# A change to a kernel

A Trainium2 kernel in raw Bass. Each change is traced through the code before it is run; then its result is given, and at the end why.

## The inputs

From the reference program:

~~~python
kernel_name = 'mk_decoder_preln_d2_seqx_r4_0ae1ba'
~~~

The reference program's inputs, by name, type and shape:

~~~text
x: float32 [2, 1024, 256]
ctx_1024: float32 [2, 77, 256]
mask_BxS2_bf0: bool [2, 77]
L0_attn_norm_w: float32 [256]
L0_attn_W_in: float32 [1024, 256]
L0_attn_conv_w: float32 [512, 1, 4]
L0_attn_conv_b: float32 [512]
L0_attn_W_x: float32 [192, 512]
L0_attn_W_dt: float32 [512, 64]
L0_attn_b_dt: float32 [512]
L0_attn_A_log: float32 [512, 64]
L0_attn_Dp: float32 [512]
L0_attn_W_out: float32 [256, 512]
L0_xattn_W_q: float32 [256, 256]
L0_xattn_W_k: float32 [256, 256]
L0_xattn_W_v: float32 [256, 256]
L0_xattn_W_o: float32 [256, 256]
L0_ffn_ln1_w: float32 [256]
L0_ffn_ln1_b: float32 [256]
L0_ffn_ln2_w: float32 [256]
L0_ffn_ln2_b: float32 [256]
L0_ffn_conv_w: float32 [256, 1, 3]
L0_ffn_attn_w: float32 [256, 768]
L0_ffn_proj_w: float32 [256, 256]
L0_ffn_router_w: float32 [256, 4]
L0_ffn_expert_wv: float32 [4, 256, 2048]
L0_ffn_expert_proj: float32 [4, 1024, 256]
L1_attn_w_qkv: float32 [768, 256]
L1_attn_w_proj: float32 [256, 256]
L1_attn_b_proj: float32 [256]
L1_xattn_W: float32 [256, 256]
L1_xattn_b: float32 [256]
L1_ffn_W1: float32 [1024, 256]
L1_ffn_b1: float32 [1024]
L1_ffn_W2: float32 [256, 1024]
L1_ffn_b2: float32 [256]
~~~

## The kernel

This version passes the check below. Parts that the changes do not touch are left out, as marked.

~~~python
import math
from contextlib import ExitStack
import concourse.bass as bass
from concourse import mybir
F32 = mybir.dt.float32
BF16 = mybir.dt.bfloat16
I32 = mybir.dt.int32
ALU = mybir.AluOpType
ACT = mybir.ActivationFunctionType
AX = mybir.AxisListType
P = 128
B, T, D = 2, 1024, 256
N = B * T
C = D // P
W = 512
NCH = N // W
CPB = T // W
DI, DS, DC, DR = 512, 64, 4, 64
CI = DI // P
PAIR = 2
DB = P // PAIR
G, NB = DS // PAIR, DI // DB
QT = W // P
H, DK = 16, 16
S2 = 77
E_, FF = 4, 1024
# ... lines 27 to 30 left out
NEG = -1e30
# ... lines 32 to 35 left out
class Signal:
    def __init__(self, sem):
        self.sem, self.base = sem, 0
    def at(self, k):
        return self.base + k
    def passed(self, k):
        self.base += k
class Core:
    def __init__(self, nc, ctx):
        self.nc, self.ctx, self.signals, self.names = nc, ctx, {}, 0
    def sb(self, name, shape, dt=F32, ctx=None):
        self.names += 1
        return (ctx or self.ctx).enter_context(self.nc.sbuf_tensor(f"{name}_{self.names}", shape, dt))
    def sig(self, name):
        if name not in self.signals:
            self.signals[name] = Signal(self.ctx.enter_context(self.nc.semaphore(name)))
        return self.signals[name]
# ... lines 53 to 55 left out
def load(k, pairs):
    moved = k.sig("moved")
    with k.nc.Block() as block:
        @block.sync
        def _(sp):
            for dst, src in pairs:
                sp.dma_start(dst, src).then_inc(moved.sem, 16)
            sp.wait_ge(moved.sem, moved.at(16 * len(pairs)))
    moved.passed(16 * len(pairs))
def norm(k, src, dst, centre=True, eps=EPS, weight=None, bias=None, loads=(), later=(), later_in=None, fills=(),
         tiles=(), beside=(), out=None, arrives=None):
    nc, ps = k.nc, k.ps
# ... lines 68 to 74 left out
    with ExitStack() as ctx:
# ... lines 76 to 87 left out
        if loads:
            moved = k.sig("moved")
            @block.sync
            def _(sp):
                for to, source in loads:
                    sp.dma_start(to, source).then_inc(moved.sem, 16)
                for to, source in later:
                    sp.dma_start(to, source).then_inc(later_in.sem, 16)
# ... lines 96 to 103 left out
        def _(pe):
# ... lines 105 to 116 left out
            def means_of_arrived(c):
                pe.wait_ge(arrives.added.sem, arrives.added.at((arriving.index(c) + 1) * C))
# ... lines 119 to 146 left out
            for n, t in enumerate(tiles):
# ... lines 148 to 164 left out
                if t.needs is not None:
                    pe.wait_ge(taken[tiles[t.needs].engine].sem, taken[tiles[t.needs].engine].at(count[t.needs]))
                multiply(pe, ps, t, n % 8).then_inc(summed.sem, 1)
        @block.vector
        def _(dve):
# ... lines 170 to 173 left out
            def invert(c):
                dve.wait_ge(var_ready.sem, var_ready.at(c + 1))
                dve.wait_ge(root_squared.sem, root_squared.at(c + 1))
                dve.scalar_tensor_tensor(rstd[:, c, :], ps[:, VAR + c, :], float(eps), r0sq[:, c, :],
                                         ALU.add, ALU.mult).then_inc(newton.sem, 1)
                dve.wait_ge(newton.sem, newton.at(c + 1))
                dve.wait_ge(halved.sem, halved.at(c + 1))
                dve.scalar_tensor_tensor(rstd[:, c, :], rstd[:, c, :], 3.0, r0[:, c, :], ALU.subtract, ALU.mult)\
                   .then_inc(rstd_ready.sem, 1)
# ... lines 183 to 185 left out
                                  ALU.mult).then_inc(scaled_dve.sem, 1)
            def finish(c):
                invert(c)
                if c >= BY_POOL:
                    scale(c)
# ... lines 191 to 196 stand in the diff
                        centre_chunk(c)
                    if c >= 2:
                        finish(c - 2)
            elif len(arriving) == NCH:
                for c in range(NCH):
                    arrives.add(dve, c)
# ... lines 203 to 220 left out
        def _(act):
# ... lines 222 to 225 left out
            def root(c):
# ... lines 227 to 233 left out
            def affine_chunk(c):
                if c < BY_POOL:
                    act.wait_ge(scaled.sem, scaled.at(c + 1))
                else:
                    act.wait_ge(scaled_dve.sem, scaled_dve.at(c - BY_POOL + 1))
                for b in range(C):
                    x = dst[:, b, c * W:(c + 1) * W]
# ... lines 241 to 246 stand in the diff
                        square(c)
                    for c in pair:
                        root(c)
            else:
                for c in range(NCH + 1):
                    if c < NCH:
                        square(c)
                    if c:
                        root(c - 1)
# ... lines 256 to 294 left out
def norm_twice(k, src, once, twice, weight, bias, loads):
    nc, ps = k.nc, k.ps
# ... lines 297 to 302 left out
    with ExitStack() as ctx:
# ... lines 304 to 365 left out
        def _(dve):
# ... lines 367 to 370 left out
            def invert(c):
                dve.wait_ge(var_ready.sem, var_ready.at(c + 1))
                dve.wait_ge(root_squared.sem, root_squared.at(c + 1))
                for j, eps in enumerate((EPS, EPS_TWICE)):
                    dve.scalar_tensor_tensor(rstd[:, c, j, :], ps[:, VAR + c, :], float(eps), r0sq[:, c, j, :],
                                             ALU.add, ALU.mult).then_inc(newton.sem, 1)
                dve.wait_ge(newton.sem, newton.at(2 * c + 2))
                dve.scalar_tensor_tensor(rstd[:, c, :, :], rstd[:, c, :, :], 3.0, r0[:, c, :, :],
                                         ALU.subtract, ALU.mult).then_inc(rstd_ready.sem, 1)
# ... lines 380 to 413 left out
class Gathered:
    chunks, by_pool = tuple(range(NCH)), 0
    def __init__(self, k, rows):
        self.k, self.rows = k, rows
        self.here = [k.sig(f"gathered{h}") for h in range(NCH)]
        self.turned, self.added = k.sig("turned"), k.sig("added")
    def fetch(self, pool):
        for t in range(N // P):
# ... lines 422 to 427 stand in the diff
            for m in range(C):
                mm = pe.transpose(self.k.ps[:, c + NCH * m, t * P:(t + 1) * P],
                                  self.rows[:, c * (W // P) + t, m * P:(m + 1) * P], self.k.ident[:])
        mm.then_inc(self.turned.sem, 1)
    def add(self, dve, c):
        dve.wait_ge(self.turned.sem, self.turned.at(c + 1))
        for m in range(C):
            x = self.k.X[:, m, c * W:(c + 1) * W]
            dve.tensor_tensor(x, x, self.k.ps[:, c + NCH * m, :], ALU.add).then_inc(self.added.sem, 1)
    def passed(self):
        for s in self.here:
            s.passed(16 * W // P)
        self.turned.passed(NCH)
        self.added.passed(NCH * C)
class Projected:
    by_pool = NCH // 2
    def __init__(self, k, chunks, products):
        self.k, self.chunks, self.products = k, chunks, products
# ... lines 446 to 451 stand in the diff
            for i, (lhs, rhs) in enumerate(prods):
                mm = pe.matmul(self.k.ps[:, c + NCH * m, :], lhs, rhs, start=(i == 0), stop=(i == len(prods) - 1))
            mm.then_inc(self.turned.sem, 1)
    def add(self, dve, c):
        for m in range(C):
            x = self.k.X[:, m, c * W:(c + 1) * W]
            dve.wait_ge(self.turned.sem, self.turned.at(self.chunks.index(c) * C + m + 1))
            dve.tensor_tensor(x, x, self.k.ps[:, c + NCH * m, :], ALU.add).then_inc(self.added.sem, 1)
# ... lines 460 to 465 stand in the diff
        self.products, self.engine, self.take, self.rows, self.cols = products, engine, take, rows, cols
        self.copies, self.chunk, self.after, self.needs, self.completes = copies, chunk, after, needs, completes
def signals_taken(k):
    return {"act": k.sig("taken_act"), "dve": k.sig("taken_dve")}
def takes_of(tiles):
# ... lines 471 to 476 left out
def multiply(pe, ps, t, bank):
    for i, (lhs, rhs) in enumerate(t.products):
        mm = pe.matmul(ps[0:t.rows, bank, 0:t.cols], lhs, rhs, start=(i == 0), stop=(i == len(t.products) - 1))
    return mm
def take_tiles(eng, name, k, tiles, beside=()):
    summed, taken, went_by = k.sig("summed"), k.sig("taken_" + name), k.sig("went_by")
    own, went = 0, 0
    for n, t in enumerate(tiles):
# ... lines 485 to 489 left out
        t.take(eng, k.ps[0:t.rows, n % 8, 0:t.cols]).then_inc(taken.sem, 1)
        own += 1
        while went < len(beside) and beside[went][0] <= n:
            if went:
                eng.wait_ge(went_by.sem, went_by.at(went))
            if beside[went][1]:
                eng.wait_ge(taken.sem, taken.at(own))
            beside[went][2](eng).then_inc(went_by.sem, 1)
            went += 1
class Pending:
    def __init__(self, fetch, invert, normalise, late, tiles, needs, attended, pairs, fetches, by_dma):
# ... lines 501 to 506 stand in the diff
    if pending:
        tiles = tiles + pending.tiles
    summed = k.sig("summed")
    taken = {"act": k.sig("taken_act"), "dve": k.sig("taken_dve")}
    followed, went_by = k.sig("followed"), k.sig("went_by")
# ... lines 512 to 516 left out
    base = 0
    if pending and pending.fetch is None:
        base, banks = 4, 4
    with nc.Block() as block:
        @block.tensor
        def _(pe):
            for n, t in enumerate(tiles):
# ... lines 524 to 528 left out
                if n >= own:
                    pe.wait_ge(pending.attended.sem, pending.attended.at(2 * pending.needs[n - own]))
                if t.needs is not None:
                    pe.wait_ge(taken[tiles[t.needs].engine].sem, taken[tiles[t.needs].engine].at(count[t.needs]))
# ... lines 533 to 536 left out
        def take_all(eng, name):
            for n, t in enumerate(tiles):
# ... lines 539 to 545 left out
                if t.engine == name:
                    eng.wait_ge(summed.sem, summed.at(n + 1))
                    t.take(eng, ps[0:t.rows, base + n % banks, 0:t.cols]).then_inc(taken[name].sem, 1)
# ... lines 549 to 556 left out
        def _(dve):
            for n, step in enumerate(beside):
# ... lines 559 to 561 left out
            if beside:
                dve.wait_ge(went_by.sem, went_by.at(len(beside)))
            take_all(dve, "dve")
        if pending and pending.fetch is not None:
            @block.sync
            def _(sp):
                pending.fetch(sp)
    summed.passed(len(tiles))
    went_by.passed(len(beside))
    followed.passed(sum(len(t.copies) for t in tiles))
# ... lines 572 to 583 stand in the diff
    return lambda eng, bank: eng.tensor_copy(dst, bank)
def steps(k, name, ops):
    chain = k.sig(name)
    with k.nc.Block() as block:
        def run(eng, mine):
# ... lines 589 to 604 left out
def opening(k, a, XN, rms_w, loads):
    nc, ps, X = k.nc, k.ps, k.X
# ... lines 607 to 613 left out
    scaled, scaled_dve, added = k.sig("scaled"), k.sig("scaled_dve"), k.sig("added")
# ... lines 615 to 622 left out
    with ExitStack() as ctx:
# ... lines 624 to 676 left out
        def _(act):
# ... lines 678 to 680 left out
            def root(c):
# ... lines 682 to 718 left out
        def _(dve):
# ... lines 720 to 723 left out
            def invert(c):
                dve.wait_ge(root_squared.sem, root_squared.at(c + 1))
                dve.scalar_tensor_tensor(rstd[:, c, :], ps[:, VAR + c, :], EPS, r0sq[:, c, :], ALU.add, ALU.mult)\
                   .then_inc(newton.sem, 1)
                dve.wait_ge(newton.sem, newton.at(c + 1))
                dve.wait_ge(halved.sem, halved.at(c + 1))
                dve.scalar_tensor_tensor(rstd[:, c, :], rstd[:, c, :], 3.0, r0[:, c, :], ALU.subtract, ALU.mult)\
                   .then_inc(rstd_ready.sem, 1)
# ... lines 732 to 743 left out
            def weigh(c):
                dve.wait_ge(rstd_ready2.sem, rstd_ready2.at(c + 1))
                dve.wait_ge(added.sem, added.at(c + 1))
# ... lines 747 to 755 left out
            for f, (root, _) in enumerate(LOG1P_PAIRS):
                dve.memset(k.roots[:, f:f + 1], root).then_inc(set_up.sem, 1)
# ... lines 758 to 778 left out
        def _(pool):
# ... lines 780 to 783 left out
            for c in range(NCH):
                wait_scaled(pool, c)
                pool.tensor_tensor(chunk(X, c), chunk(X, c), chunk(XN, c), ALU.add).then_inc(added.sem, 1)
# ... lines 787 to 800 left out
def mamba(k, a, zs, w_out):
    X = k.X
    with ExitStack() as ctx:
        room = [k.sb(n, [P, QT, NB, PAIR, DB], ctx=ctx) for n in ("dbu_even", "dbu_odd")]
        flat = [r[:, :, :, :, :].rearrange("p a b c d -> p (a b c d)") for r in room]
        XN = flat[0].rearrange("p (c n) -> p c n", c=C)
        vec = k.sb("mamba_vec", [P, CI, DC + 3], ctx=ctx)
# ... lines 808 to 815 left out
def scan_weights(a, flat):
    sizes = (C * 2 * DI, CI * (DR + 2 * DS), DI)
    at = [sum(sizes[:n]) for n in range(4)]
# ... lines 819 to 840 left out
def scan_inputs(k, b, flat, xn, w, vec, A, diag, zs, earlier, du_t, b_t, near, first_dbu, ctx):
    nc, ps = k.nc, k.ps
# ... lines 843 to 850 left out
    PAIRS, ROOM = len(LOG1P_PAIRS), 3
# ... lines 852 to 867 left out
        ("B", 1, range(1)), ("du", 0, range(QT)), ("z", 1, range(CI)), ("du", 1, range(QT))) for m in tiles]
    index = {t: n for n, t in enumerate(order)}
    def by_dve(tile):
        return tile[0] in ("C", "out") or tile[0] == "du" and tile[1] == 1
# ... lines 872 to 879 left out
    def bank(tile):
# ... lines 881 to 903 left out
    with nc.Block() as block:
        @block.tensor
        def _(pe):
            if b:
                pe.wait_ge(again.sem, again.at(16 * 4))
            for n, (kind, h, m) in enumerate(order):
# ... lines 910 to 935 left out
                else:
                    o, rows = (DR + DS, DS) if kind == "C" else (0, P)
# ... lines 938 to 944 left out
        def _(act):
            def take(kind, h, m, dst, func, source=None, **kw):
                tile = (kind, h, m)
                act.wait_ge(summed.sem, summed.at(index[tile] + 1))
                act.activation(dst, bank(tile) if source is None else source, func, **kw).then_inc(taken.sem, 1)
# ... lines 950 to 956 left out
            def take_b(h):
                turned = bank(("B", h, 0)).rearrange("p (t n) -> p t n", t=QT)
                take("B", h, 0, b_t[:, h * QT:(h + 1) * QT, :], ACT.Copy, source=turned[:, :, DR:P])
            def magnitude_of(h, m):
                act.wait_ge(summed.sem, summed.at(index["delta", h, m] + 1))
# ... lines 962 to 965 left out
            def silu_u(h, m):
                act.wait_ge(convolved.sem, convolved.at(h * CI + m + 1))
                x = u[:, m, h * W:(h + 1) * W]
                act.activation(x, x, ACT.Silu, bias=vec[:, m, DC:DC + 1]).then_inc(u_ready.sem, 1)
# ... lines 970 to 1036 left out
        def _(dve):
# ... lines 1038 to 1048 left out
            def take(tile, dst, rows=P):
                dve.wait_ge(summed.sem, summed.at(index[tile] + 1))
                dve.tensor_copy(dst, bank(tile)[0:rows, :]).then_inc(taken_dve.sem, 1)
# ... lines 1052 to 1055 left out
            def add_out(h):
                for m in range(OUT):
                    x = k.X[:, m, h * W:(h + 1) * W]
                    dve.wait_ge(summed.sem, summed.at(index["out", h, m] + 1))
                    dve.tensor_tensor(x, x, bank(("out", h, m)), ALU.add).then_inc(taken_dve.sem, 1)
# ... lines 1061 to 1097 left out
                sp.wait_ge(taken_dve.sem, taken_dve.at(take_no["C", h, 0]))
# ... lines 1099 to 1139 left out
def spread_delta(k, sp, b, h, to, here):
    rows = k.d_rows[b].rearrange("(b d) t -> d b t", d=DB)
    for n in range(PAIR):
        sp.dma_start(to[n * DB:(n + 1) * DB, :, :], rows[:, :, h * W:(h + 1) * W]).then_inc(here.sem, 16)
def scan(k, b, A, room, du_t, b_t, near, diag, zs, reload, ctx):
    nc, ps = k.nc, k.ps
# ... lines 1146 to 1157 left out
    decay, turned, scanned = k.sig("decay"), k.sig("dbu_turned"), k.sig("scanned")
# ... lines 1159 to 1166 left out
    def at(i, n):
        return slice(i + n, i + n + 1) if isinstance(i, int) else bass.ds(i + n, 1)
# ... lines 1169 to 1182 left out
    with nc.Block() as block:
        @block.sync
        def _(sp):
# ... lines 1186 to 1205 left out
            if reload:
                sp.wait_ge(turned.sem, turned.at(1 + CPB * LOOPS * UNITS))
# ... lines 1208 to 1225 left out
        def _(act):
            act.sem_inc(made.sem, 1)
            def body(q, i):
                for s in range(UNITS):
# ... lines 1230 to 1235 left out
                    for place in range(MADE_AT[blk - 1] if blk else 0, MADE_AT[blk]):
                        n, t = divmod(place, QT)
                        dbu = product(q, i, g, n, t)
                        if dbu:
                            if place == 0:
                                act.wait_ge(turned.sem, count(turned, q, i, UNITS, 1 + g * NB))
# ... lines 1242 to 1244 left out
        def _(dve):
# ... lines 1246 to 1251 left out
            def body(q, i):
                first = isinstance(i, int) and i == 0
                for s in range(UNITS):
# ... lines 1255 to 1265 left out
                    dve.wait_ge(turned.sem, count(turned, q, i, UNITS, 1 + s + 1))
# ... lines 1267 to 1272 left out
        def _(pe):
            pe.sem_inc(turned.sem, 1)
# ... lines 1275 to 1283 left out
            def turn(q, i, s):
                g, blk = divmod(s, NB)
                if blk == 0:
                    pe.wait_ge(made.sem, count(made, q, i, GB * SLICES, 1 + g * SLICES))
                pe.wait_ge(scanned.sem, count(scanned, q, i, UNITS, s + 1))
                for t in range(QT):
                    mm = pe.transpose(ps[:, DBU + s % RING, t * P:(t + 1) * P],
                                      room[g % 2][:, t, blk, :, :].rearrange("p n d -> p (n d)"), k.ident[:])
                mm.then_inc(turned.sem, 1)
# ... lines 1293 to 1315 left out
    turned.passed(STATES * UNITS + 1)
# ... lines 1317 to 1320 left out
    carried.passed(LOOPS * QUADS)
    skipped.passed(CPB)
    gated.passed(CPB * CI)
    u_here.passed(16 * CPB)
    far_here.passed(16 * PAIR)
# ... lines 1326 to 1332 stand in the diff
    OSB = 4
    krows = min(P, nk)
    for job in jobs:
        if not job.masked:
            job.qx = k.sb("qx", [P, 2, C, T], ctx=ctx)
# ... lines 1338 to 1344 stand in the diff
    fetched, attended, went_by = k.sig("fetched"), k.sig("attended"), k.sig("went_by")
    SLOTS = recip.shape[1]
# ... lines 1347 to 1352 stand in the diff
    def fetch_sums(queue, here, pair):
        e, qc, c = places[pair]
        cols = slice(qc * W, (qc + 1) * W)
        parts = k.o_rows[e, c, :, :, cols].rearrange("(j w) r t -> w j r t", w=2)
        queue.dma_start(jobs[e].q[:, c, cols], parts[0]).then_inc(here.sem, 16)
        queue.dma_start(recip[:, pair % SLOTS, :], parts[1]).then_inc(here.sem, 16)
    def normalise(dve, pair):
        e, qc, c = places[pair]
        x, inverse = jobs[e].q[:, c, qc * W:(qc + 1) * W], recip[:, pair % SLOTS, :]
        if pair < by_pool:
            here = fetched_pool[pair % SLOTS]
            dve.wait_ge(here.sem, here.at(32 * (pair // SLOTS + 1)))
        else:
            dve.wait_ge(fetched.sem, fetched.at(32))
        dve.reciprocal(inverse, inverse).then_inc(attended.sem, 1)
        dve.wait_ge(attended.sem, attended.at(2 * pair + 1))
        dve.tensor_tensor(x, x, inverse, ALU.mult).then_inc(attended.sem, 1)
    steps_of, ends = [], []
    for job in jobs:
# ... lines 1372 to 1380 left out
    with ExitStack() as c2:
        osb = k.sb("osb", [P, OSB, W], ctx=c2)
        block = c2.enter_context(nc.Block())
        @block.tensor
        def _(pe):
            def scores(s):
                job, qc, group, t, first, _, _ = steps_of[s]
                diag = causal and t * P >= qc * W
                c, par = divmod(group, 2)
                if s:
                    pe.wait_ge(weighed.sem, weighed.at(2 * s - 1))
                for j in range(4):
                    m = 2 * s + j // 2
                    rows = slice(32 * j, 32 * j + 32)
# ... lines 1395 to 1418 left out
                sums(s)
            if by_pe:
                pe.wait_ge(picks_made.sem, picks_made.at(6))
            for pair in range(by_dma, PAIRS):
                for par in range(2):
# ... lines 1424 to 1430 stand in the diff
            for m in range(2 * NS):
                first = steps_of[m // 2][4]
                act.wait_ge(score.sem, score.at(2 * m + 2))
                if m >= 4:
                    act.wait_ge(used.sem, used.at(m // 2 - 1))
                act.activation(prob[0:krows, m % 4, :, first:W],
                               ps[0:krows, 2 * (m % 3):2 * (m % 3) + 2, first:W], ACT.Exp).then_inc(weighed.sem, 1)
            if by_pe:
                act.activation(root[:, 0, 0:1], k.eps[:, 0:1], ACT.Abs_reciprocal_sqrt)
        @block.vector
        def _(dve):
            def by_halves(t):
                return t.rearrange("p (j w d) -> p j w d", w=2, d=DK)
            if by_pe:
                even, odd, ident = k.heads[:, 0:1], k.heads[:, 1:2], by_halves(k.ident[:])
                dve.tensor_scalar(pick[:, 0, 0, :], k.ident[:], even, None, ALU.mult).then_inc(picks_made.sem, 1)
                dve.tensor_scalar(pick[:, 1, 1, :], k.ident[:], odd, None, ALU.mult).then_inc(picks_made.sem, 1)
# ... lines 1448 to 1451 left out
            for n in range(NG):
                dve.wait_ge(used.sem, used.at(ends[n]))
                if n >= OSB:
                    dve.wait_ge(stored[n % OSB].sem, stored[n % OSB].at(16 * (n // OSB)))
                dve.tensor_copy(osb[:, n % OSB, :], ps[:, 6 + n % 2, :]).then_inc(copied.sem, 1)
                for step in range(2 * n, min(2 * n + 2, len(beside))):
                    if step:
                        dve.wait_ge(went_by.sem, went_by.at(step))
                    beside[step](dve).then_inc(went_by.sem, 1)
# ... lines 1461 to 1463 left out
        def _(pool):
            for pair in range(by_pool):
                for n in (2 * pair, 2 * pair + 1):
                    pool.wait_ge(stored[n % OSB].sem, stored[n % OSB].at(16 * (n // OSB + 1)))
                if pair >= SLOTS:
                    pool.wait_ge(attended.sem, attended.at(2 * (pair - SLOTS + 1)))
                fetch_sums(pool, fetched_pool[pair % SLOTS], pair)
        @block.sync
        def _(sp):
            for n in range(2 * by_dma):
                sp.wait_ge(copied.sem, copied.at(n + 1))
                c, par = divmod(n % GROUPS, 2)
                qc = n // GROUPS % CPB
                sp.dma_start(k.o_rows[n // GROUPS // CPB, c, :, par * DK:(par + 1) * DK, qc * W:(qc + 1) * W],
                             osb[:, n % OSB, :]).then_inc(stored[n % OSB].sem, 16)
            for s in range(OSB):
                sp.wait_ge(stored[s].sem, stored[s].at(16 * len(range(s, 2 * by_dma, OSB))))
# ... lines 1481 to 1488 left out
    picks_made.passed(6 if by_pe else 0)
    picked.passed(4 * by_pe)
    late = range(in_time[-1] + 1 if in_time else 0, PAIRS)
    inverted, refined = k.sig("inverted"), k.sig("refined")
    def wait_fetched(eng, pair):
        if pair < by_pool:
            here = fetched_pool[pair % SLOTS]
            eng.wait_ge(here.sem, here.at(32 * (pair // SLOTS + 1)))
        else:
            eng.wait_ge(fetched.sem, fetched.at(32))
    def invert_late(act):
        for n, pair in enumerate(late):
            if pair < by_dma:
# ... lines 1502 to 1508 stand in the diff
    def normalise_late(dve, until=PAIRS, since=0):
        for n, pair in enumerate(late):
            if not since <= pair < until:
                continue
            e, qc, c = places[pair]
            x, total, inverse = jobs[e].q[:, c, qc * W:(qc + 1) * W], recip[:, pair % SLOTS, :], root[:, n, :]
            unscaled, sums_in = x, total
# ... lines 1516 to 1522 stand in the diff
            dve.scalar_tensor_tensor(inverse, total, 2.0, inverse, ALU.subtract, ALU.mult).then_inc(refined.sem, 1)
            dve.wait_ge(refined.sem, refined.at(2 * n + 2))
            dve.scalar_tensor_tensor(x, unscaled, -1.0, inverse, ALU.mult, ALU.mult).then_inc(attended.sem, 2)
    tiles, needs = [], []
    for e, job in enumerate(jobs):
        for h in range(CPB):
            for m in range(C):
                prods = [(wo[:, c, m * P:(m + 1) * P], job.q[:, c, h * W:(h + 1) * W]) for c in range(C)]
                tiles.append(Tile(prods, "dve", add_bank(job.out[:, m, h * W:(h + 1) * W])))
                needs.append((e * CPB + h + 1) * C)
    fetches = [(fetched_pool[s], len(range(s, by_pool, SLOTS))) for s in range(SLOTS)]
    return Pending(None if by_pe else lambda sp: fetch_sums(sp, fetched, PAIRS - 1), invert_late, normalise_late,
                   len(late), tiles, needs, attended, PAIRS,
                   fetches, by_dma)
def maxima(k, jobs, nk, causal, prob, ctx):
    nc, ps = k.nc, k.ps
# ... lines 1539 to 1541 left out
    scored, maxed, turned, copied = k.sig("scored"), k.sig("maxed"), k.sig("turned"), k.sig("max_copied")
# ... lines 1543 to 1545 left out
    NJ = len(jobs)
# ... lines 1547 to 1558 left out
    with ExitStack() as c2:
        negmax = k.sb("negmax", [P, NJ, TILES, H], ctx=c2)
        far = k.sb("negmax_far", [P, NJ, TILES, H], ctx=c2)
        rows = k.sb("max_rows", [H, NJ, T], ctx=c2)
# ... lines 1563 to 1570 left out
        def _(pool):
# ... lines 1572 to 1574 left out
            for e, job in enumerate(jobs):
                pool.memset(job.vh[:], 1.0).then_inc(v_spread.sem, 1)
                pool.wait_ge(v_spread.sem, v_spread.at(5 * e + 1))
                for group in range(H // 4):
                    c, par = divmod(group, 2)
# ... lines 1580 to 1586 left out
        def _(pe):
            for f, (e, t, o, m, room, groups, masked) in enumerate(fills):
# ... lines 1589 to 1594 left out
                for n, group in enumerate(groups):
                    c, par = divmod(group, 2)
# ... lines 1597 to 1612 left out
            mm.then_inc(turned.sem, 1)
        @block.vector
        def _(dve):
# ... lines 1616 to 1631 left out
            dve.wait_ge(turned.sem, turned.at(1))
# ... lines 1633 to 1635 left out
        def _(sp):
            sp.wait_ge(copied.sem, copied.at(1))
            for e, job in enumerate(jobs):
                for group in range(H // 4):
                    c, par = divmod(group, 2)
# ... lines 1641 to 1656 left out
def cross(k, a, zs, w_out):
    X = k.X
    with ExitStack() as ctx:
# ... lines 1660 to 1662 left out
        recip = k.sb("recip", [P, B * CPB * C, W], ctx=ctx)
        root = k.sb("recip_root", [P, 4, W], ctx=ctx)
        jobs, tiles = [], []
        for b in range(B):
            kk = k.sb("kk", [P, C, S2], ctx=ctx)
            v = k.sb("v", [P, 1, D], ctx=ctx)
            jobs.append(Job(k.sb("q", [P, C, T], ctx=ctx)[:], kk[:], v, X[:, :, b * T:(b + 1) * T]))
        steps(k, "chain", [("dve", lambda e, job=job: e.memset(job.v[:], 0.0)) for job in jobs])
        for b, job in enumerate(jobs):
# ... lines 1672 to 1676 left out
        for b, job in enumerate(jobs):
            for m in range(C):
                prods = [(w[1][:, c, m * P:(m + 1) * P], cx[:, c, b * S2:(b + 1) * S2]) for c in range(C)]
                tiles.append(Tile(prods, "dve", dve_copy_to(job.kk[:, m, :]), cols=S2))
            prods = [(cx[:, c, b * S2:(b + 1) * S2], w[2][:, c, :]) for c in range(C)]
# ... lines 1682 to 1719 stand in the diff
        cross_one(k, a)
        feed_forward(k, a, w1, w2, out)
def taps(HN, hc, vec, b):
    ops = []
    for h in range(CPB):
        lo, hi = h * W, (h + 1) * W
        for c in range(C):
            x, y = HN[:, c, b * T:(b + 1) * T], hc[b][:, c, :]
            ops.append(lambda e, c=c, x=x, y=y, lo=lo, hi=hi: e.tensor_scalar(
                y[:, lo:hi], x[:, lo:hi], vec[:, c, 6:7], None, ALU.mult))
            for d in (1, 2):
                ops.append(lambda e, c=c, x=x, y=y, d=d, lo=max(lo, d), hi=hi: e.scalar_tensor_tensor(
                    y[:, lo:hi], x[:, lo - d:hi - d], vec[:, c, 6 - d:7 - d], y[:, lo:hi], ALU.mult, ALU.add))
    return ops
# ... lines 1734 to 1740 stand in the diff
    hc = hcs[b]
    PER_HALF = C * TAPS
    with ExitStack() as c2:
        crossed = k.sb("crossed_qk", [P, 2, C, W], ctx=c2)
        def rotate(x, y, cols):
            def take(e, bank):
                e.tensor_tensor(x, bank, rope[:, 0, cols], ALU.mult)
                return e.tensor_tensor(y, bank, rope[:, 1, cols], ALU.mult)
            return take
        def query(x, m, cols, par):
            return lambda e: e.activation(job.qx[:, par, m, cols], x, ACT.Copy, scale=k.heads[:, par:par + 1])
        def key(x, m, cols, par):
            return lambda e: e.activation(job.kx[:, par, m, cols], x, ACT.Identity, scale=k.heads[:, 2 + par:3 + par],
                                          bias=k.heads[:, 4 + par:5 + par])
        tiles = []
        for h in range(CPB):
            cols = slice(h * W, (h + 1) * W)
            first = len(tiles)
            for n, dst in enumerate((q, kk)):
# ... lines 1760 to 1765 left out
                tiles.append(Tile(prods, "act", copy_to(v[:, t, :]), cols=D, after=0 if b else PER_HALF * (h + 1)))
            for n, (dst, masked) in enumerate(((q, query), (kk, key))):
                for m in range(C):
                    x = dst[:, m, cols]
                    tiles.append(Tile([(swap[:], crossed[:, n, m, :])], "dve", add_bank(x), needs=first + n * C + m,
# ... lines 1771 to 1778 stand in the diff
    NT = TT + E_ - 1
    with ExitStack() as ctx:
        wv = k.sb("w_wv", [P, E_ * C * 2 * FF], ctx=ctx)
        wp = k.sb("w_down", [P, E_ * FT * D], ctx=ctx)
        wr = k.sb("w_router", [P, C, E_], ctx=ctx)
        before = k.sb("before", [P, P], ctx=ctx)
        counts = k.sb("tile_counts", [P, TT + NT + P], ctx=ctx)
        slot = k.slot
        slot_f = k.sb("slot_f", [P, TT], ctx=ctx)
        expert = k.sb("tile_expert", [1, NT + 1], I32, ctx=ctx)
        xs = k.xs.rearrange("(s p) d -> p s d", p=P)
        weights_in = k.sig("weights_in")
# ... lines 1791 to 1797 stand in the diff
        weights_in.passed(32)
def sort_tokens(k, X, H2, HN, wr, before, counts, rows, slot, slot_f, expert):
    nc, ps = k.nc, k.ps
    TT = N // P
    NT = TT + E_ - 1
    with ExitStack() as ctx:
        best = k.sb("best", [P, TT], ctx=ctx)
        free = k.sb("free", [P, TT], ctx=ctx)
        pick = k.sb("pick", [P, TT, E_], ctx=ctx)
# ... lines 1807 to 1814 left out
        logits_ready, picked, counted = k.sig("logits_ready"), k.sig("picked"), k.sig("counted")
        turned, rows_in, sorting, added = k.sig("turned"), k.sig("rows_in"), k.sig("sorting"), k.sig("added")
        logits = ps[:, 0, 0:TT * E_].rearrange("p (t e) -> p t e", e=E_)
        rank = ps[:, 1, 0:TT * E_].rearrange("p (t e) -> p e t", e=E_)
        total = ps[:, 1, TT * E_:2 * TT * E_].rearrange("p (t e) -> p e t", e=E_)
        steps_taken = 0
        with nc.Block() as block:
            @block.tensor
            def _(pe):
# ... lines 1824 to 1828 left out
                def turn(g):
                    if g >= 6:
                        pe.wait_ge(rows_in.sem, rows_in.at(g - 5))
                    for t in (2 * g, 2 * g + 1):
                        for c in range(C):
                            mm = pe.transpose(ps[:, 2 + g % 6, (t % 2) * D + c * P:(t % 2) * D + (c + 1) * P],
                                              HN[:, c, t * P:(t + 1) * P], k.ident[:])
                    mm.then_inc(turned.sem, 1)
# ... lines 1837 to 1843 left out
            def _(act):
                for g in range(TT // 2):
                    act.wait_ge(turned.sem, turned.at(g + 1))
# ... lines 1847 to 1849 left out
            def _(pool):
                pool.tensor_tensor(X[:], X[:], H2[:], ALU.add).then_inc(added.sem, 1)
                pool.wait_ge(added.sem, added.at(1))
# ... lines 1853 to 1900 left out
class Beat:
    def __init__(self, i, c):
        self.i, self.c = i, c
    def times(self, per, extra=0):
        return per * self.c + extra if self.i is None else self.i * (2 * per) + (per * self.c + extra)
    def wait(self, eng, signal, per, extra):
        if self.i is not None or per * self.c + extra > 0:
            eng.wait_ge(signal.sem, self.times(per, signal.base + extra))
    def next(self, n=1):
        return Beat(self.i, self.c + n)
def run_tiles(k, wv, wp, rows, slot, slot_f, places, expert, weights_in, NT, late, ctx):
    nc, ps = k.nc, k.ps
    FT = FF // P
# ... lines 1914 to 1927 left out
    pair, gated, hidden = k.sig("pair"), k.sig("gated"), k.sig("hidden")
# ... lines 1929 to 1941 left out
    with nc.Block() as block:
        @block.gpsimd
        def _(pool):
            for t in range(N // P):
                pool.indirect_dma_start(k.xs, bass.IndirectOffsetOnAxis(ap=slot[:, t:t + 1], axis=0),
                                        rows[:, t, :], None).then_inc(scattered.sem, 16)
        @block.sync
        def _(sp):
# ... lines 1950 to 1961 left out
            sp.wait_ge(scattered.sem, scattered.at(16 * (N // P)))
# ... lines 1963 to 1967 left out
            sp.wait_ge(late_in.sem, late_in.at(16 * len(late)))
        @block.tensor
        def _(pe):
# ... lines 1971 to 2026 left out
            pe.wait_ge(weights_in.sem, weights_in.at(32))
# ... lines 2028 to 2092 left out
def linear(k, w, wo, bias, same, w1, w2):
    nc, ps, X = k.nc, k.ps, k.X
    with ExitStack() as ctx:
# ... lines 2096 to 2100 left out
        tiles = []
        for h in range(NCH):
            for t in range(h * W // P, (h + 1) * W // P):
# ... lines 2104 to 2106 left out
                tiles.append(Tile([(x[c], w[:, c, 2 * D:3 * D]) for c in range(C)], "dve",
                                  lambda e, bank, t=t: e.tensor_copy(
# ... lines 2109 to 2118 left out
        beside = [(1, False, lambda e: e.tensor_reduce(s[:, 0:1], w1[:], AX.X, ALU.add, apply_absolute_value=True)),
                  (3, False, lambda e: e.tensor_reduce(s[:, 1:2], w2[:], AX.X, ALU.add, apply_absolute_value=True)),
                  (SCALE, True, lambda e: e.reciprocal(r[:], r[:]))]
        later = ternary_steps(w1[:], r[:, 0:1], space[:]) + ternary_steps(w2[:], r[:, 1:2], space[:])
        beside += [(SCALE + 2 * n, False, step) for n, step in enumerate(later)]
        norm(k, X, XN, fills=[(vt[:, :, :, P:P + 1], 1.0)], tiles=tiles, beside=beside,
             arrives=Gathered(k, o[:, :, :].rearrange("p c n -> p (c n)").rearrange("p (t d) -> p t d", d=D)))
# ... lines 2126 to 2132 left out
        tiles = []
# ... lines 2134 to 2139 left out
        r0 = k.sb("root", [P, 2, W], ctx=ctx)
        r0sq = k.sb("root_sq", [P, 2, W], ctx=ctx)
        recip = k.sb("recip", [P, 2, W], ctx=ctx)
        summed, root, root_sq = k.sig("lin_summed"), k.sig("lin_root"), k.sig("lin_root_sq")
        newton, attended = k.sig("lin_newton"), k.sig("lin_attended")
        projected, added = k.sig("lin_projected"), k.sig("lin_added")
        SUM, Z, OUT = 0, 2, 4
        NT = NCH * C
        with nc.Block() as block:
            @block.tensor
            def _(pe):
                def products(n):
                    h, c = divmod(n, C)
                    cols = slice(h * W, (h + 1) * W)
                    if n >= 2:
                        pe.wait_ge(attended.sem, attended.at(n - 1))
# ... lines 2156 to 2158 left out
                def project_out(h):
                    pe.wait_ge(attended.sem, attended.at((h + 1) * C))
                    if h >= 2:
                        pe.wait_ge(added.sem, added.at((h - 1) * C))
                    for m in range(C):
# ... lines 2164 to 2166 left out
                        mm.then_inc(projected.sem, 1)
# ... lines 2168 to 2194 left out
                def add(h):
                    for m in range(C):
                        x = X[:, m, h * W:(h + 1) * W]
                        dve.wait_ge(projected.sem, projected.at(h * C + m + 1))
                        dve.scalar_tensor_tensor(x, ps[:, OUT + (h % 2) * C + m, :], bias[:, m:m + 1], x,
                                                 ALU.add, ALU.add).then_inc(added.sem, 1)
# ... lines 2201 to 2208 left out
def cross_one(k, a):
    nc, ps, X = k.nc, k.ps, k.X
    G = W // P
    with ExitStack() as ctx:
# ... lines 2213 to 2221 left out
        total = k.sb("total", [P, NCH, G], ctx=ctx)
# ... lines 2223 to 2227 left out
        tiles = []
# ... lines 2229 to 2239 left out
        turned, copied, summed, added = k.sig("one_turned"), k.sig("one_copied"), k.sig("one_summed"), k.sig("one_added")
# ... lines 2241 to 2244 left out
        with nc.Block() as block:
            @block.tensor
            def _(pe):
# ... lines 2248 to 2255 left out
                def turn(h):
                    pe.wait_ge(weighed.sem, weighed.at(h + 1))
                    if h >= 2:
                        pe.wait_ge(copied.sem, copied.at(h - 1))
                    for g in range(G):
                        mm = pe.transpose(ps[0:S2, TURN + h % 2, g * P:(g + 1) * P], sc[:, h, g, :], k.ident[:])
                    mm.then_inc(turned.sem, 1)
# ... lines 2263 to 2312 left out
                def add(h):
                    for m in range(C):
                        x = X[:, m, h * W:(h + 1) * W]
                        dve.wait_ge(summed.sem, summed.at(h * C + m + 1))
                        dve.tensor_tensor(x, x, ps[:, 2 * (h % 2) + m, :], ALU.add).then_inc(added.sem, 1)
# ... lines 2318 to 2345 left out
def feed_forward(k, a, w1, w2, out):
    X = k.X
    FT = FF // P
# ... lines 2349 to 2353 left out
        tiles = []
# ... lines 2355 to 2380 left out
def build(nc, a, out, stages=None):
    ctx = ExitStack()
    with ctx:
        k = Core(nc, ctx)
        k.ps = ctx.enter_context(nc.psum_tensor("ps", [P, 8, W], F32))
# ... lines 2386 to 2392 left out
        k.d_rows = nc.dram_tensor("d_rows", (B, DI, T), F32).ap()
# ... lines 2394 to 2419 left out
def lay_out(i):
# ... lines 2421 to 2435 left out
    late = np.where(np.arange(P)[None, :] > np.arange(P)[:, None], NEG, 0.0).astype(np.float32)
# ... lines 2437 to 2447 left out
    wq, wk, wv = np.split(g["L0_ffn_attn_w"], 3, axis=1)
# ... lines 2449 to 2458 left out
    taps = g["L0_ffn_conv_w"]
# ... lines 2460 to 2491 left out
~~~

## The check

Each version is built for the chip and then run in the instruction-level simulator with its race detector on. The run must end, and the outputs must be finite and agree with the reference within bounds. A version can fail by a data race, a semaphore race, a deadlock, NaN or inf, wrong values, a read of memory that it has not written, or a refusal by the build. The simulator fills memory that was never written with NaN and refuses most reads of bytes that still belong to an earlier tile.

## Change 1, to the kernel above

~~~diff
--- before.py
+++ after.py
@@ -191,6 +191,8 @@
             def centre_arrived(c):
                 dve.wait_ge(arrives.added.sem, arrives.added.at((arriving.index(c) + 1) * C))
                 centre_chunk(c)
+            if arrives:
+                arrives.prepare_dve(dve)
             if not arrives:
                 for c in range(NCH + 2):
                     if centre and c < NCH:
@@ -241,6 +243,8 @@
                     act.activation(x, x, ACT.Identity, scale=weight[:, b:b + 1],
                                    bias=bias[:, b:b + 1] if bias is not None else 0.0).then_inc(normed.sem, 1)
             act.activation(first[:], k.eps[:, 0:1], ACT.Abs_reciprocal_sqrt).then_inc(root_ready.sem, 1)
+            if arrives:
+                arrives.prepare_act(act)
             if arrives and len(arriving) < NCH:
                 for pair in ((0, 1), (2, 3)):
                     for c in pair:
@@ -422,6 +426,10 @@
             pool.indirect_dma_start(self.rows[:, t, :], None, self.k.ys,
                                     bass.IndirectOffsetOnAxis(ap=self.k.slot[:, t:t + 1], axis=0))\
                 .then_inc(self.here[t * P // W].sem, 16)
+    def prepare_act(self, act):
+        pass
+    def prepare_dve(self, dve):
+        pass
     def turn(self, pe, c):
         pe.wait_ge(self.here[c].sem, self.here[c].at(16 * W // P))
         for t in range(W // P):
@@ -446,6 +454,10 @@
         self.turned, self.added = k.sig("projected"), k.sig("added")
     def fetch(self, pool):
         pass
+    def prepare_act(self, act):
+        pass
+    def prepare_dve(self, dve):
+        pass
     def turn(self, pe, c):
         for m in range(C):
             prods = self.products(c, m)
@@ -460,6 +472,32 @@
     def passed(self):
         self.turned.passed(len(self.chunks) * C)
         self.added.passed(len(self.chunks) * C)
+class Attended:
+    by_pool = NCH // 2
+    def __init__(self, k, into, pending):
+        self.k, self.into, self.pending = k, into, pending
+        self.chunks = tuple(range(NCH - CPB, NCH))
+        self.turned, self.added = k.sig("projected"), k.sig("added")
+    def fetch(self, pool):
+        pass
+    def prepare_act(self, act):
+        self.pending.invert(act)
+    def prepare_dve(self, dve):
+        self.pending.normalise(dve)
+    def turn(self, pe, c):
+        for m in range(C):
+            n = self.chunks.index(c) * C + m
+            pe.wait_ge(self.pending.attended.sem, self.pending.attended.at(2 * self.pending.needs[n]))
+            multiply(pe, self.k.ps, self.pending.tiles[n], c + NCH * m).then_inc(self.turned.sem, 1)
+    def add(self, dve, c):
+        for m in range(C):
+            x = self.into[:, m, c * W:(c + 1) * W]
+            dve.wait_ge(self.turned.sem, self.turned.at(self.chunks.index(c) * C + m + 1))
+            dve.tensor_tensor(x, x, self.k.ps[:, c + NCH * m, :], ALU.add).then_inc(self.added.sem, 1)
+    def passed(self):
+        self.turned.passed(len(self.chunks) * C)
+        self.added.passed(len(self.chunks) * C)
+        self.pending.passed(self.k)
 class Tile:
     def __init__(self, products, engine, take, rows=P, cols=W, copies=(), chunk=None, after=0, needs=None,
                  completes=None):
@@ -501,6 +539,13 @@
         self.invert, self.late = invert, late
         self.fetch, self.normalise, self.tiles, self.needs = fetch, normalise, tiles, needs
         self.attended, self.pairs, self.fetches, self.by_dma = attended, pairs, fetches, by_dma
+    def passed(self, k):
+        k.sig("fetched").passed(0 if self.fetch is None else 32)
+        for signal, n in self.fetches:
+            signal.passed(32 * n)
+        k.sig("attended").passed(2 * self.pairs)
+        k.sig("inverted").passed(2 * self.late)
+        k.sig("refined").passed(2 * self.late)
 def project(k, tiles, banks=8, pending=None, beside=()):
     nc, ps = k.nc, k.ps
     own = len(tiles)
@@ -572,12 +617,7 @@
     for name in taken:
         taken[name].passed(done[name])
     if pending:
-        k.sig("fetched").passed(0 if base else 32)
-        for signal, n in pending.fetches:
-            signal.passed(32 * n)
-        k.sig("attended").passed(2 * pending.pairs)
-        k.sig("inverted").passed(2 * pending.late)
-        k.sig("refined").passed(2 * pending.late)
+        pending.passed(k)
 def copy_to(dst, func=ACT.Copy, scale=1.0):
     return lambda eng, bank: eng.activation(dst, bank, func, scale=scale)
 def dve_copy_to(dst):
@@ -1326,7 +1366,7 @@
 class Job:
     def __init__(self, q, kk, v, out):
         self.q, self.kk, self.v, self.out, self.masked = q, kk, v, out, False
-def attention(k, jobs, nk, causal, recip, root, lag, wo, ctx, beside=(), by_pe=0):
+def attention(k, jobs, nk, causal, recip, root, lag, wo, ctx, beside=(), picks_to=()):
     nc, ps = k.nc, k.ps
     KT = (nk + P - 1) // P
     GROUPS = H // 4
@@ -1338,7 +1378,7 @@
             job.kx = k.sb("kx", [P, 2, C, nk], ctx=ctx)
         job.vh = k.sb("vh", [P, GROUPS, 4, KT, 2 * DK], ctx=ctx)
     prob = k.sb("prob", [P, 4, 2, W], ctx=ctx)
-    pick = k.sb("pick", [P, 2, 2, P], ctx=ctx) if by_pe else None
+    pick = k.sb("pick", [P, 2, 2, P], ctx=ctx) if picks_to else None
     maxima(k, jobs, nk, causal, prob, ctx)
     score, weighed, used, copied = k.sig("score"), k.sig("weighed"), k.sig("used"), k.sig("copied")
     stored = [k.sig(f"o_stored{n}") for n in range(OSB)]
@@ -1347,6 +1387,7 @@
     fetched_pool = [k.sig(f"fetched_pool{n}") for n in range(SLOTS)]
     PAIRS = len(jobs) * CPB * C
     places = [(e, qc, c) for e in range(len(jobs)) for qc in range(CPB) for c in range(C)]
+    by_pe = len(picks_to)
     by_dma = PAIRS - by_pe
     by_pool = by_dma if by_pe else PAIRS - 1
     picks_made, picked = k.sig("picks_made"), k.sig("picked")
@@ -1424,7 +1465,7 @@
                     n = 2 * pair + par
                     pe.wait_ge(copied.sem, copied.at(n + 1))
                     for w in (1, 0):
-                        pe.matmul(ps[:, 2 * (pair - by_dma) + w, :], pick[:, w, par, :], osb[:, n % OSB, :],
+                        pe.matmul(ps[:, picks_to[pair - by_dma][w], :], pick[:, w, par, :], osb[:, n % OSB, :],
                                   start=(par == 0), stop=(par == 1)).then_inc(picked.sem, 1)
         @block.scalar
         def _(act):
@@ -1502,7 +1543,7 @@
                 wait_fetched(act, pair)
                 total = recip[:, pair % SLOTS, :]
             else:
-                total = ps[:, 2 * (pair - by_dma) + 1, :]
+                total = ps[:, picks_to[pair - by_dma][1], :]
             act.activation(root[:, n, :], total, ACT.Abs_reciprocal_sqrt).then_inc(inverted.sem, 1)
             act.wait_ge(inverted.sem, inverted.at(2 * n + 1))
             act.activation(root[:, n, :], root[:, n, :], ACT.Square).then_inc(inverted.sem, 1)
@@ -1516,7 +1557,7 @@
             if pair < by_dma:
                 wait_fetched(dve, pair)
             else:
-                unscaled, sums_in = [ps[:, 2 * (pair - by_dma) + w, :] for w in range(2)]
+                unscaled, sums_in = [ps[:, bank, :] for bank in picks_to[pair - by_dma]]
             dve.wait_ge(inverted.sem, inverted.at(2 * n + 2))
             dve.tensor_tensor(total, sums_in, inverse, ALU.mult).then_inc(refined.sem, 1)
             dve.wait_ge(refined.sem, refined.at(2 * n + 1))
@@ -1682,38 +1723,40 @@
             tiles.append(Tile(prods, "dve", dve_copy_to(job.v[0:S2, 0, :]), rows=S2, cols=D))
         norm(k, X, XN, loads=[(cx[:], a["ctx"])] + [(t[:], a["cross_" + n]) for t, n in zip(w, "qkvo")], tiles=tiles,
              arrives=Projected(k, tuple(range(NCH - CPB, NCH)), lambda c, m: out_products(zs, w_out, c - (NCH - CPB), m)))
-        pending = attention(k, jobs, S2, False, recip, root, 9, w[3], ctx, by_pe=2)
+        pending = attention(k, jobs, S2, False, recip, root, 9, w[3], ctx, picks_to=((0, 1), (2, 3)))
         project(k, [], pending=pending)
 def decoder(k, a, out):
     X = k.X
     with ExitStack() as ctx:
         H2 = k.sb("H2", [P, C, N], ctx=ctx)
         vec = k.sb("ffn_vec", [P, C, 4 + TAPS], ctx=ctx)
+        room1 = k.sb("tail_then_rows_then_linear", [P, C * N], ctx=ctx)[:, :]
+        sizes = (C * T, C * D, 2 * W, W)
+        at = [sum(sizes[:n]) for n in range(len(sizes) + 1)]
+        last_q, wo, recip, root = [room1[:, at[n]:at[n + 1]] for n in range(len(sizes))]
+        last_q, wo = last_q.rearrange("p (c n) -> p c n", c=C), wo.rearrange("p (c n) -> p c n", c=C)
+        recip, root = recip.rearrange("p (s n) -> p s n", s=2), root.rearrange("p (s n) -> p s n", s=1)
         with ExitStack() as c1:
             HN = k.sb("HN", [P, C, N], ctx=c1)
             w = k.sb("w_attn", [P, C, 3 * D], ctx=c1)
             swap = k.sb("swap", [P, P], ctx=c1)
-            wo = k.sb("w_proj", [P, C, D], ctx=c1)
             rope = k.sb("rope", [P, 2, T], ctx=c1)
             norm_twice(k, X, H2, HN, vec[:, :, 0], vec[:, :, 1],
-                       [(vec[:], a["ffn_vec"]), (w[:], a["ffn_attn"]), (wo[:], a["ffn_proj"]), (rope[:], a["rope"]),
+                       [(vec[:], a["ffn_vec"]), (w[:], a["ffn_attn"]), (wo, a["ffn_proj"]), (rope[:], a["rope"]),
                         (swap[:], a["swap"])])
-            qs = [k.sb("q", [P, C, T], ctx=c1) for b in range(B)]
-            recip = k.sb("recip", [P, 2, W], ctx=c1)
-            root = k.sb("recip_root", [P, 1, W], ctx=c1)
+            qs = [k.sb("q", [P, C, T], ctx=c1)[:] for b in range(B - 1)] + [last_q]
             hc = [k.sb("hc", [P, C, T], ctx=c1) for b in range(B)]
             pending = None
             for b in range(B):
                 with ExitStack() as c2:
                     pending = causal_batch(k, b, HN, hc, H2, vec, w, wo, swap, rope, qs[b], recip, root, pending, c2)
-            project(k, [], pending=pending)
-        room = [k.sb(n, [P, C * N], ctx=ctx)[:, :] for n in ("hn_then_ff", "rows_then_linear")]
+        room = [k.sb("hn_then_ff", [P, C * N], ctx=ctx)[:, :], room1]
         w1, w2 = room[0][:, 0:C * FF], room[0][:, C * FF:C * FF + FF // P * D]
         sizes = (C * 3 * D, C * D, C, P)
         at = [sum(sizes[:n]) for n in range(len(sizes) + 1)]
         w, wo, bias, same = [room[1][:, at[n]:at[n + 1]] for n in range(len(sizes))]
         w, wo = w.rearrange("p (c n) -> p c n", c=C), wo.rearrange("p (c n) -> p c n", c=C)
-        experts(k, a, H2, vec, room[0].rearrange("p (c n) -> p c n", c=C), room[1].rearrange("p (t d) -> p t d", d=D),
+        experts(k, a, H2, vec, Attended(k, H2, pending), room[0].rearrange("p (c n) -> p c n", c=C), room[1].rearrange("p (t d) -> p t d", d=D),
                 [(w, a["lin_qkv"]), (w1, a["ff_w1"]), (w2, a["ff_w2"]), (wo, a["lin_proj"]),
                  (bias, a["lin_bias"]), (same, a["same_head"])])
         linear(k, w, wo, bias, same, w1, w2)
@@ -1734,7 +1777,7 @@
 def causal_batch(k, b, HN, hcs, H2, vec, w, wo, swap, rope, q, recip, root, pending, ctx):
     kk = k.sb("kk", [P, C, T], ctx=ctx)
     v = k.sb("v", [P, T // P, D], ctx=ctx)
-    job = Job(q[:], kk[:], v, H2[:, :, b * T:(b + 1) * T])
+    job = Job(q, kk[:], v, H2[:, :, b * T:(b + 1) * T])
     job.qx = k.sb("qx", [P, 2, C, T], ctx=ctx)
     job.kx = k.sb("kx", [P, 2, C, T], ctx=ctx)
     job.masked = True
@@ -1771,8 +1814,9 @@
                                       copies=[masked(x, m, cols, par) for par in range(2)]))
         project(k, tiles, pending=pending, beside=taps(HN, hcs, vec, 0) if b == 0 else ())
     return attention(k, [job], T, True, recip, root, 3, wo, ctx,
-                     beside=taps(HN, hcs, vec, b + 1) if b + 1 < B else (), by_pe=0 if b + 1 < B else 1)
-def experts(k, a, H2, vec, HN, rows, late):
+                     beside=taps(HN, hcs, vec, b + 1) if b + 1 < B else (),
+                     picks_to=() if b + 1 < B else ((3, 5),))
+def experts(k, a, H2, vec, arrives, HN, rows, late):
     nc, ps, X = k.nc, k.ps, k.X
     FT = FF // P
     TT = N // P
@@ -1791,7 +1835,7 @@
         norm(k, H2, HN, weight=vec[:, :, 2], bias=vec[:, :, 3],
              loads=[(wr[:], a["router"]), (before[:], a["before"]), (counts[:], a["tile_counts"]),
                     (xs, k.zeros[:].rearrange("p (a d) -> p a d", a=1).broadcast_to([P, NT, D]))],
-             later=[(wv[:], a["expert_wv"]), (wp[:], a["expert_proj"])], later_in=weights_in)
+             later=[(wv[:], a["expert_wv"]), (wp[:], a["expert_proj"])], later_in=weights_in, arrives=arrives)
         sort_tokens(k, X, H2, HN, wr, before, counts, rows, slot, slot_f, expert)
         with ExitStack() as c2:
             run_tiles(k, wv, wp, rows, slot, slot_f, counts[:, TT + NT:], expert, weights_in, NT, late, c2)
~~~

### Trace

1. Hunks in order.
- `norm`, DVE: `arrives.prepare_dve(dve)` before any centring.
- `norm`, ACT: `arrives.prepare_act(act)` after the `first` activation, before any square.
- `Gathered` and `Projected`: empty prepare methods.
- `Attended`: chunks (2, 3), by_pool 2, semaphores `projected` and `added`, PSUM banks c + 4m.
- `Pending.passed`: the five semaphore advances that were in `project`.
- `attention`: `by_pe` becomes `picks_to`; the pick banks are now named.
- `cross`: `((0, 1), (2, 3))`.
- `decoder`: `room1` holds the last q, `wo`, `recip` and `root`; the last `project` is gone.
- `causal_batch`: q passed as an access pattern, pick banks (3, 5).
- `experts`: `norm` now gets `arrives`.

2. Pick banks in `cross`. The old form was `2 * (pair - by_dma) + w`, giving banks 0, 1 and 2, 3. `picks_to[pair - by_dma][w]` gives the same. `by_pe = len(picks_to)` is 2, as before. In `invert_late`, element [1] is the old `+ 1`, and `normalise_late` unpacks (unscaled, sums) in the same order. Nothing changes there.

3. Pick banks 3 and 5 in the last causal batch. PAIRS = 1·2·2 = 4, by_pe = 1, by_dma = 3, so pair 3 takes groups n = 6 and 7. Could an exp still be reading bank 3 or 5? Scores use banks `2 * (m % 3)` and the next one, so 0 to 5. The picks follow the last `sums(s)` on PE and wait for `copied.at(7)` and `copied.at(8)`. The copy of the last group waits for `used.at(ends[n])`, so the last weighted sums are done, and they consume the last exps. All score banks have been read. The two picks accumulate in separate banks, so start on one cannot clear the written-bits of the other.

4. Layout of `room1`. Sizes are C*T = 2048, C*D = 512, 2W = 1024, W = 512, which add up to 4096 = C*N. Rearranged shapes are q [P,2,1024], wo [P,2,256], recip [P,2,512], root [P,1,512]. `SLOTS = recip.shape[1]` stays 2. The removed q, wo, recip and root took 8 + 2 + 4 + 2 KiB, the same 16 KiB, so the attention peak does not grow. During `norm_twice` about 14 KiB is live earlier, but `hc`, kk, qx and kx are not yet there. In `experts` both 16 KiB rooms were already live.

5. Lifetimes. Does the late work read anything closed with c1? `pending` reads `wo` and `job.q` through its products, and `recip` and `root`; all four are in `room1`. Output is `job.out`, a slice of H2. `HN` is now `hn_then_ff`, which lands on c1's bytes, and `norm` writes only there. `rows` and the linear weights overlay `room1`, but they are used in `sort_tokens` and `run_tiles`, after `norm`'s block. `wo` is written by the `norm_twice` load, q by the projections of batch 1. For pair 3, recip slot 1 and root slot 0 are written by DVE and ACT before they are read. No orphaned read remains.

6. Indices of `Attended.turn`. `tiles` are built for h in 0, 1 and m in 0, 1, so n = 0..3 equals `chunks.index(c) * C + m`. With b = 1, `job.out` covers columns 1024 to 2047, which are chunks 2 and 3. `needs` is 2, 2, 4, 4, so waits are attended 4, 4, 8, 8 above the base. In-time pairs raise attended by 1 + 1 each and a late one by 2, giving 8 at the end. Chunks 0 and 1 of H2 come from batch 0's pending, which batch 1's `project` already added.

7. Can the late chain hang? ACT reads bank 5 into root and raises inverted; DVE waits for `inverted.at(2)`, then refined 1 and 2, then adds 2 to attended. ACT's prepare needs only data of the earlier block. DVE's prepare needs only ACT. PE's `turn(3)` waits for attended 8. Even if PE reaches `turn(3)` before any mean, DVE and ACT get there without PE. The cycle does not exist.

8. Bank 3. Chunk 3 writes banks 3 and 7. Is bank 3 still being read as `unscaled`? The DVE instruction that reads it is the one that carries `.then_inc(attended.sem, 2)`, and PE waits for that full count before the write. Chunk 2 writes banks 2 and 6 after attended 4, possibly while DVE reads 3 and 5; those banks are disjoint.

9. Bank 5. `norm` keeps variances in `VAR + c`; the value of VAR and the bank of the means are left out. With means in 0 to 3 and variances in 4 to 7, the variance of chunk 1 lands in bank 5. Could it collide with the late reads? ACT's invert comes before `square(1)` in program order. DVE's read of bank 5 raises refined 1, which DVE waits for before going on to centre chunk 1. The square needs that centred chunk and the variance needs the square, so both reads are finished. The Trainium skill's PSUM page says two engines on one bank and quadrant raise a collision, and here the semaphores separate them. A mean in bank 5 would be unordered, but no printed line places one there.

10. `norm` with weight and a partial arrival. This pairing is new. ACT's partial branch squares (0, 1), roots them, then (2, 3). `affine_chunk` waits on `scaled` for c < BY_POOL and on `scaled_dve` at c - BY_POOL + 1, so a by_pool of 2 fits. Its call sites are left out; scaling depends on roots already issued, so affine after the roots cannot block them.

11. Adds and semaphores. `add` on DVE waits for `projected` 1 to 4, reads banks 2, 6, 3, 7 and raises `added` 1 to 4; `means_of_arrived` waits for 2 and then 4. The means of a chunk therefore overwrite its bank only after the add read it. `passed` advances by 4 and 4, as `Projected` does. `Pending.passed` gives fetched 0, attended 8, and inverted and refined 2 × late; before, `base` was 4 exactly when fetch was None, so the totals agree. `sort_tokens` reuses `added` from the advanced base.

12. Forecast. Indices, counts, lifetimes and space agree. The riskiest access is the variance of chunk 1 in bank 5 beside the late sums, closed by `arrives.prepare_dve(dve)` standing ahead of centring together with the refined wait. The left-out mean bank and affine calls are the remaining doubt. A pass is expected.

Verdict before the run: it passes the check (chance of passing: 83 in 100).

### Result

The version passed the check. It also gave the right result on a Trainium2 chip.

## Why change 1 passed

A near version failed with a data race:

~~~text
PsumBankConflict: PSUM bank conflict (core 0): DVE READ(ps) and the earlier PE WRITE(ps) both use PSUM bank 7, partitions 0-31, and nothing orders them: the earlier instruction is PE instruction #7637 and engine DVE is only synchronized with PE instructions through #7636.
Prior Instruction I-14606 :  PE Matmult wait:S[copied]>=31 out=[dt.float32@ps_set+3584:[[4096, 128], [1, 512]]] in=[dt.float32@osb_126_set+1024:[[2048, 128], [1, 512]], dt.float32@pick_122_set+256:[[512, 128], [1, 128]]] start_tensor_calc=True stop_tensor_calc=False tile_size=(128, 128) tile_position=(0, 0)  update:S[picked]++1
[cut]
~~~

From that version to this one:

~~~diff
--- before.py
+++ after.py
@@ -1816,5 +1816,5 @@
     return attention(k, [job], T, True, recip, root, 3, wo, ctx,
                      beside=taps(HN, hcs, vec, b + 1) if b + 1 < B else (),
-                     picks_to=() if b + 1 < B else ((3, 7),))
+                     picks_to=() if b + 1 < B else ((3, 5),))
 def experts(k, a, H2, vec, arrives, HN, rows, late):
     nc, ps, X = k.nc, k.ps, k.X
~~~

The riskiest place is the pick destination `picks_to[pair - by_dma][w]`, now `((3, 5),)` for the last causal batch. Group results sit in banks 6 and 7 until DVE runs `dve.tensor_copy(osb[:, n % OSB, :], ps[:, 6 + n % 2, :])`. Pair 3 handles groups 6 and 7. The pick for `par == 0` waits only for `copied.at(7)`, which covers group 6. Group 7's copy out of bank 7 may still be pending.

The near version had `((3, 7),)`. Its message names a DVE read and a PE write on bank 7; the matmul writes at ps offset 3584 = 7 × 512, starts and does not stop the accumulation, and waits for `copied` 31. That is the `par == 0`, `w = 1` pick of group 6, with base 24. The part of the message shown does not print the DVE partner; in the printed code, group 7's copy is the only copy out of bank 7 that `copied.at(7)` leaves open. The code shows the missing wait; the Trainium skill's PSUM page gives the rule that two engines may not use one bank and quadrant at once.

Banks 3 and 5 are never copy banks. They are score banks, used earlier by the exps, and the picks follow the last `sums(s)` on PE. Later, `unscaled` holds bank 3 until attended reaches its full count, which `Attended.turn` awaits before chunk 3 writes there.

The trace in hindsight. The forecast was right, but the trace only partly reached the deciding risk. Step 3 asked only about exps in banks 3 and 5. It did not set the picks against the copies from banks 6 and 7, which the near version's failure shows to be the hazard. Step 12 named the variance of chunk 1 in bank 5 as the riskiest access instead.

Step 5 is false at "`norm` writes only there": `Attended.add` writes H2 inside that block too, through `dve.tensor_tensor(x, x, ...)`.

Step 3's appeal to the last group's copy covers only the `par == 1` pick; for `par == 0` it rests on the left-out wait in `sums`. Steps 9 and 11 guess the banks of means and variances, and step 10 guesses the affine calls. The simulator found no conflict there; the result does not reveal those lines. Step 8's attended argument stands.

To carry over. When a change moves a matmul result to another PSUM bank, list every reader of that bank's earlier contents, and compare the matmul's wait count with the count at which the last such reader has finished.
